# Cross-attention followed by a routed mixture-of-experts feed-forward layer

A Trainium2 kernel in raw Bass, and a series of changes to it. Each change is traced through the code, then its result is given.

Five engine programs run side by side and are ordered only by semaphore counts. Tokens pass in four chunks of 512 through normalisation, query projection, masked attention, output projection and routing, in the order of `STAGES`, and TensorE's small results alternate between two PSUM banks that `jobs` numbers. The routed rows go to the DRAM tensor `rows`; Pool then gathers each expert's tokens into `xg`. For expert after expert VectorE normalises into `gn`, TensorE transposes, ScalarE copies into `gT`, two matmul layers run around a Gelu, and VectorE adds the bias, multiplies by the gate and adds the residual before Pool scatters the rows to the output. The slots of `gn` and `gT` alternate with the parity of the expert, and the counts `t_full` and `h_full` guard their reuse.

## The inputs

The reference program's inputs, by name, type and shape:

~~~text
x: float32 [2, 1024, 256]
ctx_1024: float32 [2, 154, 256]
mask_BxSxS2_bk0: bool [2, 1024, 154]
L0_xattn_Wq: float32 [256, 256]
L0_xattn_Wkv: float32 [256, 512]
L0_xattn_Wproj: float32 [256, 256]
L0_xattn_bproj: float32 [256]
L0_ffn_router_w: float32 [8, 256]
L0_ffn_w1: float32 [8, 256, 1024]
L0_ffn_b1: float32 [8, 1024]
L0_ffn_w2: float32 [8, 1024, 256]
L0_ffn_b2: float32 [8, 256]
~~~

## The kernel

This version passes the check below. Parts that the changes do not touch are left out, as marked.

~~~python
from contextlib import ExitStack
import concourse.bass as bass
from concourse import mybir
F32 = mybir.dt.float32
F32R = mybir.dt.float32r
BF16 = mybir.dt.bfloat16
I32 = mybir.dt.int32
U8 = mybir.dt.uint8
ALU = mybir.AluOpType
ACT = mybir.ActivationFunctionType
AX_X = mybir.AxisListType.X
P = 128
NEG = -1.0e30
EPS = 1e-5
HEADS = 16
STAGES = [
    ("proj", 0), ("keys", 0), ("mask", 0), ("scan", 0), ("proj", 1), ("mask", 1), ("small", 0),
    ("mix", 0), ("keys", 1), ("proj", 2), ("mask", 2), ("fold", 0),
    ("mix", 1), ("proj", 3), ("mask", 3), ("fold", 1),
    ("mix", 2), ("fold", 2), ("mix", 3), ("fold", 3), ("route", 3), ("assign", 0),
]
ROUTE_AT = 8
class Count:
    def __init__(self, engine, semaphore):
        self.engine, self.semaphore, self.n = engine, semaphore, 0
    def up(self, instruction):
        instruction.then_inc(self.semaphore, 1)
        self.n += 1
    def settle(self):
        self.engine.wait_ge(self.semaphore, self.n)
def small_jobs(tiles):
    jobs = []
    for stage, c in STAGES:
        if stage == "proj":
            jobs += [(("xT", c, k), "act") for k in range(2)] + [(("q", c, k), "dve") for k in range(2)]
        if stage == "keys":
            jobs += [(("ctxT", c), "act"), (("k", c, 0), "dve"), (("k", c, 1), "dve"), (("v", c), "dve"), (("vr", c), "dve")]
        if stage == "mask":
            jobs += [(("maskT", c), "act")]
        if stage == "scan":
            jobs += [(("max", c), "act")]
        if stage == "small":
            jobs += [(("rT",), "act"), (("b1T",), "act")]
        if stage == "mix":
            if c:
                jobs += route_jobs(c - 1, tiles)
            if c < 3:
                jobs += [(("max", c + 1), "act")]
        if stage == "fold":
            jobs += [(("fold", c, t), "dve") for t in range(tiles)]
        if stage == "route":
            jobs += route_jobs(c, tiles)
        if stage == "assign":
            jobs += [(("cum",), "dve"), (("slots",), "dve")]
    return jobs
def route_jobs(c, tiles):
    return [(("nT", c, t), "act") for t in range(tiles)] + [(("logits", c), "dve")]
def build(nc, x, ctx, mask, wq, wkv, wproj, bproj, router, w1, b1, w2, b2, out):
    B, N, D = x.shape
    M = ctx.shape[1]
    H = HEADS
    DH = D // H
    E, _, F = w1.shape
    KC = D // P
    HH = H // KC
    G = H // 2
    CH = 512
    NCH = B * N // CH
    PER_B = N // CH
    TT = CH // P
    T = B * N // P
    MR = M - P
    RP = 32
    MP = P + RP
    UN = 10
    AU = 5
    CAP = max(-(-3 * B * N // (2 * E)), 1)
    JT = CAP // P
    J = E * JT
    FC = F // P
    ROW = D + 4
    NTOK = B * N
    SCALE = float(DH) ** -0.5
    assert D == 256 and NCH == 4 and 0 < MR < RP and CAP % P == 0 and E % 2 == 0 and H * DH == D
    FAR = float(2 * NTOK)
    x_t = x.rearrange("b (t p) d -> p (b t) d", p=P)
    mask_t = mask.rearrange("b (t p) m -> p (b t) m", p=P)
    out_rows = out.rearrange("b n d -> (b n) d")
    out_t = out.rearrange("b (t p) d -> p (b t) d", p=P)
    rows = nc.dram_tensor("rows", [NTOK, ROW], F32, kind="Internal").ap()
    rows_t = rows.rearrange("(t p) d -> p t d", p=P)
    jobs = small_jobs(TT)
    job_at = {name: n for n, (name, _) in enumerate(jobs)}
    with ExitStack() as stack:
        def make(scope):
            def sb(name, shape, dt=F32):
                return scope.enter_context(nc.sbuf_tensor(name, shape, dt))
            return sb
        sb = make(stack)
        def sem(name):
            return stack.enter_context(nc.semaphore(name))
        bank = [stack.enter_context(nc.psum_tensor(f"bank{i}", [P, 512], F32)) for i in range(8)]
        a_bank, st_bank, o_bank, z_bank, small_bank = bank[0:2], bank[2:4], bank[4], bank[5], bank[6:8]
        t_bank, y_bank, h_bank = bank[0:2], bank[2:4], bank[4:8]
        ident = sb("ident", [P, P])
        xr = sb("xr", [P, T, ROW])
        b1T = sb("b1T", [P, E * FC])
# ... lines 108 to 179 left out
        over = sa("over", [P, T, JT])
        pslot = sa("pslot", [P, T])
        spare = negm[:, :, :].rearrange("p t m -> p (t m)")
        psel = spare[:, 0:T * P].rearrange("p (t m) -> p t m", t=T)
        what = spare[:, T * P:T * (P + 3 * J)].rearrange("p (t c j) -> p t c j", t=T, c=3)
        jsel = spare[:, T * (P + 3 * J):T * (P + 4 * J)].rearrange("p (t j) -> p t j", t=T)
        slots = sa("slots", [P, 3, J])
        attention.close()
        w1_sb.append(sb("w1_sb1", [P, KC, F]))
        w2_sb.append(sb("w2_sb1", [P, FC, D]))
        xg = sb("xg", [P, J, ROW])
        b2_sb = sb("b2_sb", [P, E, D])
        gn = sb("gn", [P, 2, JT, D])
        gT = sb("gT", [P, 2, KC, CAP])
        hT = sb("hT", [P, FC, CAP])
        y1 = sb("y1", [P, JT, D])
        l_x = [sem(f"l_x{c}") for c in range(NCH)]
        l_ctx, l_wq, l_mask, l_small = sem("l_ctx"), sem("l_wq"), sem("l_mask"), sem("l_small")
        l_ks = [sem(f"l_ks{b}") for b in range(B)]
        l_qs = [sem(f"l_qs{i}") for i in range(2)]
        l_max = [sem(f"l_max{i}") for i in range(2)]
        l_rows, l_out, l_b2 = sem("l_rows"), sem("l_out"), sem("l_b2")
        l_w = [sem(f"l_w{s}") for s in range(2)]
        l_gather = [sem(f"l_gather{s}") for s in range(2)]
        l_store = [sem(f"l_store{j}") for j in range(JT)]
        pool_step, dve_step = sem("pool_step"), sem("dve_step")
        consts_made, mask_made, xn_made, rstd_made, xb_made, kdlo_made = (
            sem("consts_made"), sem("mask_made"), sem("xn_made"), sem("rstd_made"), sem("xb_made"), sem("kdlo_made"))
        small_full, small_act, small_dve = sem("small_full"), sem("small_act"), sem("small_dve")
        scan_full, scan_read = sem("scan_full"), sem("scan_read")
        st_full, exp_done, pv_done, att_made = sem("st_full"), sem("exp_done"), sem("pv_done"), sem("att_made")
# ... lines 211 to 217 left out
        def unit_of(u):
            return (u // 4, u % 4) if u < 8 else (None, u - 8)
        def pv_batch_of(u):
            return min(u // 4, 2)
        def act_count(name):
            return sum(who == "act" for _, who in jobs[:job_at[name] + 1])
        def dve_count(name):
            return sum(who == "dve" for _, who in jobs[:job_at[name] + 1])
        def small(name):
            return small_bank[job_at[name] % 2]
        block = stack.enter_context(nc.Block())
        @block.sync
        def _(sp):
            def load_x(c):
                sp.dma_start(xr[:, c * TT:(c + 1) * TT, 0:D], x_t[:, c * TT:(c + 1) * TT, :]).then_inc(l_x[c], 16)
            def keys(b):
                for half in range(KC):
                    sp.wait_ge(kdhi_made, b * KC + half + 1)
# ... lines 236 to 238 left out
                    for gg in range(G // KC):
                        g = half * (G // KC) + gg
                        for blk, kd in enumerate((kd_hi, kd_hi, kd_lo)):
# ... lines 242 to 245 left out
                            rest = ks_rest[b][to, g, c0:c0 + 2 * RP].bitcast(F32).rearrange("p (a m) -> p a m", a=2)
                            sp.dma_start(rest, src[:, :, P:MP]).then_inc(l_ks[b], 16)
            def proj(c):
                sp.wait_ge(qlo_made, KC * (c + 1))
                if c >= 2:
                    sp.wait_ge(st_full, 2 * UN * (c - 1))
                else:
                    sp.wait_ge(consts_made, 1)
                for g in range(G):
                    half, gg = g // (G // KC), g % (G // KC)
                    for blk, q in enumerate((q_hi, q_lo, q_hi)):
                        sp.dma_start(qs[c % 2][32 * blk:32 * blk + 32, g, :].bitcast(F32),
                                     q[32 * gg:32 * gg + 32, half, :].bitcast(F32)).then_inc(l_qs[c % 2], 16)
            def maxima(c):
                sp.wait_ge(small_act, act_count(("max", c)))
                if c >= 2:
                    sp.wait_ge(st_full, 2 * UN * (c - 1))
                for g in range(G):
                    sp.dma_start(qs[c % 2][96:98, g, :].bitcast(F32),
                                 nmT[2 * g:2 * g + 2, :].bitcast(F32)).then_inc(l_max[c % 2], 16)
            def store_rows(c):
                sp.wait_ge(gate_made, c + 1)
                sl = slice(c * TT, (c + 1) * TT)
                sp.dma_start(rows_t[:, sl, :], xr[:, sl, :]).then_inc(l_rows, 16)
                sp.dma_start(out_t[:, sl, :], xr[:, sl, 0:D]).then_inc(l_out, 16)
            def load_expert(e, s):
                e_ = bass.ds(e, 1) if not isinstance(e, int) else slice(e, e + 1)
                sp.dma_start(w1_sb[s][:, :, :], w1[e_].rearrange("e (k p) f -> p (e k) f", p=P)).then_inc(l_w[s], 16)
                sp.dma_start(w2_sb[s][:, :, :], w2[e_].rearrange("e (k p) d -> p (e k) d", p=P)).then_inc(l_w[s], 16)
# ... lines 275 to 294 left out
                    maxima(c)
                if stage == "mix":
                    if c:
                        store_rows(c - 1)
                    if c < NCH - 1:
                        maxima(c + 1)
                if stage == "route":
                    store_rows(c)
            sp.wait_ge(tok_made, 1)
            sp.dma_start(b2_sb[:, :, :], b2.rearrange("(a e) d -> a e d", a=1).to_broadcast([P, E, D])).then_inc(l_b2, 16)
            load_expert(1, 1)
            with sp.Fori(1, E // 2) as it:
                for s in range(2):
                    sp.wait_ge(y_full, it * (2 * JT) + (s - 1) * JT)
                    load_expert(it * 2 + s, s)
        @block.gpsimd
        def _(pool):
            steps = Count(pool, pool_step)
            p = nc.gpsimd
            def make_consts():
                steps.up(p.memset(ident[:, :], 0.0))
                steps.up(p.memset(neghalf[:, :], -0.5))
                steps.settle()
                steps.up(p.affine_select(out=ident[:, :], in_=ident[:, :], compare_op=ALU.not_equal, fill=1.0,
                                         base=0, pattern=[[-1, P]], channel_multiplier=1))
                steps.up(p.memset(onesb[:, :], 1.0))
                steps.up(p.memset(headsel[:, :], 1.0))
                steps.up(p.memset(pairsel[:, :, :], 1.0))
                steps.settle()
                steps.up(p.tensor_copy(identb[:, :], ident[:, :]))
                steps.up(p.affine_select(out=trib[:, :], in_=onesb[:, :], compare_op=ALU.is_ge, fill=0.0,
# ... lines 326 to 328 left out
                steps.up(p.affine_select(out=pairsel[:, :, :], in_=pairsel[:, :, :], compare_op=ALU.is_equal, fill=0.0,
                                         base=-96, pattern=[[-1, 2], [0, P]], channel_multiplier=1))
                steps.settle()
                steps.up(p.affine_select(out=headsel[:, :], in_=headsel[:, :], compare_op=ALU.is_ge, fill=0.0,
                                         base=DH - 1, pattern=[[DH, HH]], channel_multiplier=-1))
                for t in (z_main, z_rest):
                    steps.up(p.memset(t[:, :, :], 0.0))
                steps.up(p.memset(ctxT[:, :, M:MP], 0.0))
                for t in v_main + v_rest:
                    steps.up(p.memset(t[:], 0.0))
                for t in ks_rest:
                    steps.up(p.memset(t[:].bitcast(F32), 0.0))
                for t in ks_main:
                    steps.up(p.memset(t[:].bitcast(F32), 0.0))
                for i in range(2):
                    steps.settle()
                    steps.up(p.memset(qs[i][96:P, :, :].bitcast(F32), 0.0))
                steps.settle()
                steps.up(p.memset(negm[:, :, P:], 0.0))
                steps.settle()
                for a in range(2):
                    steps.up(p.memset(z_main[:, a, DH * a:DH * a + DH], 1.0))
                for i in range(4):
                    steps.settle()
                    steps.up(p.memset(z_rest[32 * i:32 * i + MR + 1, i // 2, DH * (i % 2):DH * (i % 2) + DH], 1.0))
                steps.settle()
                p.memset(var2[:, :], 0.0).then_inc(consts_made, 1)
            def make_late_consts():
                steps.up(p.iota(lane[:, :], pattern=[[1, P]], base=0, channel_multiplier=0,
                                allow_small_or_imprecise_dtypes=True))
                steps.up(p.iota(part[:, :], pattern=[[0, 1]], base=0, channel_multiplier=1,
                                allow_small_or_imprecise_dtypes=True))
                steps.up(p.iota(tileno[:, :, :], pattern=[[1, T], [0, J]], base=0, channel_multiplier=0,
                                allow_small_or_imprecise_dtypes=True))
                steps.up(p.iota(first[:, :, :], pattern=[[0, TT], [-1, E]], base=E, channel_multiplier=0,
                                allow_small_or_imprecise_dtypes=True))
                steps.up(p.iota(ebase[:, :, :], pattern=[[0, T], [JT, E]], base=0, channel_multiplier=0,
                                allow_small_or_imprecise_dtypes=True))
                steps.up(p.memset(xr[:, :, D + 2:ROW], 0.0))
                steps.settle()
                p.memset(var2[:, :], 0.0).then_inc(consts_made, 1)
            def make_mask(c):
                sl = slice(c * TT, (c + 1) * TT)
                if c == 0:
                    pool.wait_ge(l_mask, 16)
                p.tensor_scalar(negm[:, sl, 0:P], mask_sb[:, sl, 0:P], NEG, None, ALU.mult)
                for i in range(4):
                    ins = p.tensor_scalar(negm[:, sl, P + RP * i:P + RP * i + MR], mask_sb[:, sl, P:M], NEG, None, ALU.mult)
                ins.then_inc(mask_made, 1)
            def proj(c):
                pool.wait_ge(stats_made, c + 1)
                steps.up(p.tensor_scalar(var[:, :], mv[:, :, 1], EPS, None, ALU.add))
                steps.settle()
                steps.up(p.tensor_tensor(rstd[:, :], var[:, :], neghalf[:, :], ALU.pow))
                steps.settle()
                if c:
                    pool.wait_ge(small_full, job_at[("xT", c - 1, KC - 1)] + 1)
                for t in range(TT):
                    ins = p.tensor_scalar(xn[:, t, :], xr[:, c * TT + t, 0:D], mv[:, t, 0:1], rstd[:, t:t + 1],
# ... lines 388 to 391 left out
                if c == 1:
                    make_mask(1)
                    make_mask(2)
                    make_mask(3)
                    pool.wait_ge(l_small, 64)
                for cc in {0: [], 1: [0, 1], 2: [2], 3: [3]}[c]:
                    pool.wait_ge(xn_made, cc + 1)
                    for t in range(cc * TT, (cc + 1) * TT):
                        ins = p.tensor_tensor(xr[:, t, 0:D], xr[:, t, 0:D], bp_sb[:, :], ALU.add)
                    ins.then_inc(xb_made, 1)
            def keys(b):
                for half in range(KC):
                    pool.wait_ge(klo_made, b * KC + half + 1)
                    if b:
                        pool.wait_ge(l_ks[b - 1], 16 * 6 * G)
                    ins = p.tensor_tensor(kd_lo[:, half], k_lo[:, half, :].bitcast(F32).unsqueeze(1).to_broadcast([P, HH, MP]),
                                          headsel[:, :].unsqueeze(2).to_broadcast([P, HH, MP]), ALU.mult)
                    ins.then_inc(kdlo_made, 1)
            def fold(c):
                sl = slice(c * TT, (c + 1) * TT)
                pool.wait_ge(x1_made, c + 1)
                steps.up(p.tensor_scalar(var2[:, :], xr[:, sl, D + 1], EPS, None, ALU.add))
                steps.settle()
                p.tensor_tensor(xr[:, sl, D + 1], var2[:, :], neghalf[:, :], ALU.pow).then_inc(rstd_made, 1)
            make_consts()
            for stage, c in STAGES:
# ... lines 418 to 423 left out
                if stage == "fold":
                    fold(c)
            pool.wait_ge(tok_made, 1)
            pool.wait_ge(l_rows, 16 * NCH)
            def gather(e):
                if e >= 2:
                    pool.wait_ge(l_gather[e % 2], 16 * JT * (e // 2))
                for j in range(JT * e, JT * (e + 1)):
                    p.indirect_dma_start(xg[:, j, :], None, rows, bass.IndirectOffsetOnAxis(ap=tok_load[:, j:j + 1], axis=0),
                                         bounds_check=NTOK - 1, oob_is_err=False).then_inc(l_gather[e % 2], 16)
            gather(0)
            gather(1)
            pool.wait_ge(l_out, 16 * NCH)
            for e in range(E):
                if e + 2 < E:
                    gather(e + 2)
                for j in range(JT):
                    pool.wait_ge(y_made, JT * (e + 1) + j + 1)
                    p.indirect_dma_start(out_rows, bass.IndirectOffsetOnAxis(ap=tok_store[:, JT * e + j:JT * e + j + 1], axis=0),
                                         xg[:, JT * e + j, 0:D], None, bounds_check=NTOK - 1, oob_is_err=False).then_inc(l_store[j], 16)
            for j in range(JT):
                pool.wait_ge(l_store[j], 16 * E)
        @block.tensor
        def _(pe):
            mm, tr = nc.tensor.matmul, nc.tensor.transpose
            def open_small(name):
                n = job_at[name]
                if n >= 2:
                    before = jobs[n - 2][0]
                    if jobs[n - 2][1] == "act":
                        pe.wait_ge(small_act, act_count(before))
                    else:
                        pe.wait_ge(small_dve, dve_count(before))
                return small(name)
            def proj(c):
                pe.wait_ge(xn_made, c + 1)
                if c == 0:
# ... lines 461 to 466 left out
                if c == 0:
                    pe.wait_ge(l_wq, 16)
                pe.wait_ge(small_act, act_count(("xT", c, KC - 1)))
                for half in range(KC):
                    ps = open_small(("q", c, half))
                    for k in range(KC):
                        ins = mm(ps[:, :], wq_sb[:, k, half * P:(half + 1) * P], xT[:, k, :], start=(k == 0), stop=(k == KC - 1))
                    ins.then_inc(small_full, 1)
            def keys(b):
                if b == 0:
                    pe.wait_ge(l_ctx, 48)
# ... lines 478 to 481 left out
                ins.then_inc(small_full, 1)
                pe.wait_ge(small_act, act_count(("ctxT", b)))
                for half in range(KC):
                    ps = open_small(("k", b, half))
# ... lines 486 to 496 left out
            def turn_mask(c):
                pe.wait_ge(mask_made, c + 1)
                ps = open_small(("maskT", c))[:, :].bitcast(BF16)
                for t in range(TT):
                    for r in range(2):
                        ins = tr(ps[:, r * CH + t * P:r * CH + (t + 1) * P], negm[:, c * TT + t, r * P:(r + 1) * P], identb[:, :])
                ins.then_inc(small_full, 1)
            def scan(c, i):
                t, u = divmod(i, AU)
                n = c * TT * AU + i
# ... lines 507 to 526 left out
            def maxima(c):
                pe.wait_ge(max_made, c + 1)
                ps = open_small(("max", c))
                for t in range(TT):
                    ins = tr(ps[0:H, t * P:(t + 1) * P], mxx[:, t, :], ident[:, :])
                ins.then_inc(small_full, 1)
            def scores(c, i):
# ... lines 534 to 536 left out
                if i == 0:
                    pe.wait_ge(l_qs[c % 2], 16 * 3 * G * (c // 2 + 1))
                    pe.wait_ge(l_max[c % 2], 16 * G * (c // 2 + 1))
                    pe.wait_ge(small_act, act_count(("maskT", c)))
                    if c % PER_B == 0:
                        pe.wait_ge(l_ks[b], 16 * 6 * G)
# ... lines 543 to 603 left out
            def fold(c):
                pe.wait_ge(att_made, 2 * c + 2)
                if c == 0:
                    pe.wait_ge(l_small, 64)
                for t in range(TT):
                    ps = open_small(("fold", c, t))
                    for k in range(KC):
                        ins = mm(ps[:, 0:D], att[:, k, t * P:(t + 1) * P], wp_sb[:, k, :], start=(k == 0), stop=(k == KC - 1))
                    ins.then_inc(small_full, 1)
            def turn_small():
                pe.wait_ge(l_small, 64)
                ps = open_small(("rT",))
                for k in range(KC):
                    ins = tr(ps[:, k * E:(k + 1) * E], r_sb[:, k * P:(k + 1) * P], ident[0:E, 0:E])
                ins.then_inc(small_full, 1)
                ps = open_small(("b1T",))
                tr(ps[:, 0:E * FC], b1_sb[:, :], ident[0:E * FC, 0:E * FC]).then_inc(small_full, 1)
# ... lines 621 to 656 left out
            def turn(e, s):
                for j in range(JT):
                    if j == 0:
                        pe.wait_ge(gn_made, e + 1)
                    pe.wait_ge(gT_made, JT * e + j + 1)
                    ps = t_bank[(JT * s + j) % 2]
                    for k in range(KC):
                        ins = tr(ps[:, k * P:(k + 1) * P], gn[:, s, j, k * P:(k + 1) * P], ident[:, :])
                    ins.then_inc(t_full, 1)
            def expert(it, s, last):
                e = it * 2 + s
                pe.wait_ge(l_w[s], it * 32 + 32)
                pe.wait_ge(gT_made, e * JT + (JT + 2))
                for f in range(FC):
                    pe.wait_ge(h_made, e * FC + (f + 1))
                    ps = h_bank[f % 4]
                    for k in range(KC):
                        ins = mm(ps[:, 0:CAP], w1_sb[s][:, k, f * P:(f + 1) * P], gT[:, s, k, :], start=(k == 0), stop=(k == KC - 1))
                    ins.then_inc(h_full, 1)
                if not last:
                    turn(e + 1, 1 - s)
                for j in range(JT):
                    if j == 0:
                        pe.wait_ge(h_made, e * FC + (FC + 4))
                    pe.wait_ge(y_read, e * JT + (j + 1))
                    ps = y_bank[(JT * s + j) % 2]
                    for f in range(FC):
                        ins = mm(ps[:, 0:D], hT[:, f, j * P:(j + 1) * P], w2_sb[s][:, f, :], start=(f == 0), stop=(f == FC - 1))
                    ins.then_inc(y_full, 1)
# ... lines 686 to 692 left out
        def _(act):
            a = nc.scalar
            def full(name):
                act.wait_ge(small_full, job_at[name] + 1)
                return small(name)
            def proj(c):
                if c:
                    act.wait_ge(small_full, job_at[("q", c - 1, KC - 1)] + 1)
                for k in range(KC):
                    ps = full(("xT", c, k))
                    a.activation(xT[:, k, :], ps[:, :], ACT.Copy).then_inc(small_act, 1)
                for half in range(KC):
                    ps = full(("q", c, half))
                    if c and half == 0:
                        act.wait_ge(scan_full, TT * AU * c)
                        act.wait_ge(l_qs[(c - 1) % 2], 16 * 3 * G * ((c - 1) // 2 + 1))
                        act.wait_ge(qlo_made, KC * c)
                    a.activation(q_hi[:, half, :], ps[:, :], ACT.Copy).then_inc(qhi_made, 1)
            def keys(b):
                ps = full(("ctxT", b))
                if b:
                    act.wait_ge(small_full, job_at[("vr", b - 1)] + 1)
                a.activation(ctxT[:, :, 0:M], ps[:, 0:KC * MP].rearrange("p (k m) -> p k m", k=KC)[:, :, 0:M],
                             ACT.Copy).then_inc(small_act, 1)
                for half in range(KC):
                    ps = full(("k", b, half))
                    if b:
                        act.wait_ge(kdhi_made, KC * b)
                        act.wait_ge(klo_made, KC * b)
                    a.activation(k_hi[:, half, :], ps[:, 0:MP], ACT.Copy).then_inc(khi_made, 1)
            def turn_mask(c):
                ps = full(("maskT", c))
                if c >= 2:
                    act.wait_ge(st_full, 2 * UN * (c - 1))
                a.activation(maskT[c % 2][:, :, :].rearrange("p r n -> p (r n)"), ps[:, :].bitcast(BF16), ACT.Copy).then_inc(small_act, 1)
            def maxima(c):
                ps = full(("max", c))
                if c:
                    act.wait_ge(l_max[(c - 1) % 2], 16 * G * ((c - 1) // 2 + 1))
                a.activation(nmT[:, :], ps[0:H, :], ACT.Copy, scale=-1.0).then_inc(small_act, 1)
            def exponentials(c, i):
                n = 2 * UN * c + i
                hf, u = divmod(n, UN)
                act.wait_ge(st_full, n + 1)
                if hf:
                    act.wait_ge(pv_done, 3 * (hf - 1) + pv_batch_of(u) + 1)
                a.activation(pt[:, n % UN, :], st_bank[n % 2][:, :], ACT.Exp, scale=SCALE).then_inc(exp_done, 1)
            def route(c):
                for t in range(TT):
                    ps = full(("nT", c, t))
                    if c and t == 0:
                        act.wait_ge(small_full, job_at[("logits", c - 1)] + 1)
                    a.activation(xn2T[:, t, :, :].rearrange("p k n -> p (k n)"), ps[:, 0:D], ACT.Copy).then_inc(small_act, 1)
                act.wait_ge(below_made, c + 1)
                a.activation(lex[:, :, :], below[:, :, :], ACT.Exp).then_inc(lex_made, 1)
            for stage, c in STAGES:
# ... lines 749 to 756 left out
                if stage == "small":
                    ps = full(("rT",))
                    a.activation(rT[:, :, :].rearrange("p k e -> p (k e)"), ps[:, 0:KC * E], ACT.Copy).then_inc(small_act, 1)
                    ps = full(("b1T",))
                    a.activation(b1T[:, :], ps[:, 0:E * FC], ACT.Copy).then_inc(small_act, 1)
                if stage == "mix":
                    for i in range(2 * UN):
                        exponentials(c, i)
                        if c and i == ROUTE_AT:
                            route(c - 1)
                    if c < NCH - 1:
                        maxima(c + 1)
                if stage == "route":
                    route(c)
            def turned(e, s):
                for j in range(JT):
                    act.wait_ge(t_full, JT * e + j + 1)
                    if j == 0 and not (isinstance(e, int) and e == 0):
                        act.wait_ge(h_full, e * FC)
                    a.activation(gT[:, s, :, j * P:(j + 1) * P], t_bank[(JT * s + j) % 2][:, 0:D].rearrange("p (k n) -> p k n", k=KC),
                                 ACT.Copy).then_inc(gT_made, 1)
            def expert(it, s, last):
                e = it * 2 + s
                for f in range(FC):
                    act.wait_ge(h_full, e * FC + (f + 1))
                    a.activation(hT[:, f, :], h_bank[f % 4][:, 0:CAP], ACT.Gelu, bias=b1T[:, bass.ds(e * FC + f, 1)]
                                 if not isinstance(e, int) else b1T[:, e * FC + f:e * FC + f + 1]).then_inc(h_made, 1)
                if not last:
                    turned(e + 1, 1 - s)
            act.sem_inc(h_made, 4)
            act.sem_inc(gT_made, 2)
            turned(0, 0)
            with act.Fori(0, E // 2 - 1) as it:
                expert(it, 0, False)
# ... lines 791 to 794 left out
        def _(dve):
            steps = Count(dve, dve_step)
            v = nc.vector
            def full(name):
                dve.wait_ge(small_full, job_at[name] + 1)
                return small(name)
            def proj(c):
                dve.wait_ge(l_x[c], 16)
                if c:
# ... lines 804 to 810 left out
                for half in range(KC):
# ... lines 812 to 817 left out
                    dve.engine_nop().then_inc(small_dve, 1)
            def keys(b):
                for half in range(KC):
                    ps = full(("k", b, half))
                    dve.wait_ge(khi_made, KC * b + half + 1)
                    if b:
                        dve.wait_ge(kdlo_made, KC * b)
                    v.tensor_tensor(k_lo[:, half, :], ps[:, 0:MP], k_hi[:, half, :].bitcast(F32), ALU.subtract).then_inc(klo_made, 1)
                    dve.wait_ge(klo_made, KC * b + half + 1)
                    dve.engine_nop().then_inc(small_dve, 1)
# ... lines 828 to 832 left out
                    v.tensor_tensor(kd_hi[:, half], k_hi[:, half, :].bitcast(F32).unsqueeze(1).to_broadcast([P, HH, MP]),
                                    headsel[:, :].unsqueeze(2).to_broadcast([P, HH, MP]), ALU.mult).then_inc(kdhi_made, 1)
                ps = full(("v", b))
                to = v_main[b][:, :, :].rearrange("p (g a) c -> p g a c", a=2)
# ... lines 837 to 845 left out
                ins.then_inc(small_dve, 1)
                dve.wait_ge(small_dve, dve_count(("vr", b)))
                dve.engine_nop().then_inc(v_made, 1)
            def selectors(b):
                for g in range(G):
                    steps.up(v.tensor_copy(ks_main[b][96:P, g, :, :], pairsel[96:P, :, :]))
                    c0 = 2 * RP * (g % 2)
                    steps.up(v.tensor_copy(ks_rest[b][96:P, g, c0:c0 + 2 * RP].rearrange("p (a m) -> p a m", a=2),
                                           pairsel[96:P, :, 0:RP]))
                steps.settle()
                dve.engine_nop().then_inc(sel_made, 1)
            def scan(c, i):
                t, u = divmod(i, AU)
                n = c * TT * AU + i
                dve.wait_ge(scan_full, n + 1)
                if i == 0 and c:
                    dve.wait_ge(max_made, c)
                if u < 4:
                    v.tensor_reduce(mx[:, t, 4 * u:4 * u + 4], a_bank[n % 2][:, :].rearrange("p (h m) -> p h m", h=4),
                                    AX_X, ALU.max).then_inc(scan_read, 1)
                else:
                    v.tensor_reduce(mxr[:, t, :], a_bank[n % 2][:, :].rearrange("p (h m) -> p h m", h=H),
                                    AX_X, ALU.max).then_inc(scan_read, 1)
            def maxima(c):
                dve.wait_ge(scan_read, TT * AU * (c + 1))
                if c:
                    dve.wait_ge(small_full, job_at[("max", c - 1)] + 1)
                v.tensor_tensor(mxx[:, :, :], mx[:, :, :], mxr[:, :, :], ALU.max).then_inc(max_made, 1)
            def divide(c, half):
                hf = 2 * c + half
                dve.wait_ge(pv_done, 3 * hf + 3)
                if half == 0 and c:
                    dve.wait_ge(small_full, job_at[("fold", c - 1, TT - 1)] + 1)
                if hf:
                    dve.wait_ge(att_made, hf)
                steps.up(v.reciprocal(rz[:, :], z_bank[:, :]))
                steps.settle()
                v.tensor_tensor(att[:, half, :], o_bank[:, :], rz[:, :], ALU.mult).then_inc(att_made, 1)
# ... lines 884 to 897 left out
            def route(c):
                sl = slice(c * TT, (c + 1) * TT)
                dve.wait_ge(rstd_made, c + 1)
                for t in range(TT):
                    tt = c * TT + t
                    if tt >= 2:
                        last = ("nT", (tt - 2) // TT, (tt - 2) % TT)
                        dve.wait_ge(small_full, job_at[last] + 1)
                    v.tensor_scalar(xn2[:, t % 2, :], xr[:, tt, 0:D], xr[:, tt, D:D + 1], xr[:, tt, D + 1:D + 2],
                                    ALU.subtract, ALU.mult).then_inc(xn2_made, 1)
# ... lines 908 to 911 left out
                v.tensor_copy(lg[:, :, :].rearrange("p t e -> p (t e)"), ps[:, 0:TT * E]).then_inc(small_dve, 1)
                dve.wait_ge(small_dve, dve_count(("logits", c)))
                steps.up(v.tensor_reduce(lmax[:, :], lg[:, :, :], AX_X, ALU.max))
                steps.settle()
# ... lines 916 to 931 left out
            def assign():
# ... lines 933 to 936 left out
                steps.up(v.tensor_tensor(ebs[:, :, :], ebase[:, :, :], onehot[:, :, :], ALU.mult))
                dve.wait_ge(small_dve, dve_count(("cum",)))
                steps.settle()
                steps.up(v.tensor_reduce(pos[:, :], cum[:, :, :], AX_X, ALU.add))
# ... lines 941 to 961 left out
                v.tensor_copy(slots[:, :, :].rearrange("p c j -> p (c j)"), ps[:, 0:3 * J]).then_inc(small_dve, 1)
                dve.wait_ge(small_dve, dve_count(("slots",)))
                steps.up(v.scalar_tensor_tensor(out=tok[:, :], in0=slots[:, 1, :], scalar=float(P), in1=slots[:, 0, :],
                                                op0=ALU.mult, op1=ALU.add))
# ... lines 966 to 994 left out
                        maxima(c + 1)
                    divide(c, 1)
                if stage == "fold":
                    fold(c)
                if stage == "route":
                    route(c)
                if stage == "assign":
                    assign()
            def at(t, e, j):
                return t[:, bass.ds(e * JT + j, 1), :] if not isinstance(e, int) else t[:, e * JT + j:e * JT + j + 1, :]
            def normalise(e, s, uses):
                for j in range(JT):
                    if j == 0:
                        dve.wait_ge(l_gather[s], uses * (16 * JT))
                        if not (isinstance(e, int) and e == 0):
                            dve.wait_ge(t_full, e * JT)
                    r = at(xg, e, j)
                    ins = v.tensor_scalar(gn[:, s, j, :], r[:, 0, 0:D], r[:, 0, D:D + 1], r[:, 0, D + 1:D + 2],
                                          ALU.subtract, ALU.mult)
                ins.then_inc(gn_made, 1)
            def expert(it, s, last):
                e = it * 2 + s
                if not last:
                    normalise(e + 1, 1 - s, it + (1 + s))
                for j in range(JT):
                    dve.wait_ge(y_full, e * JT + (j + 1))
                    dve.wait_ge(y_made, e * JT + (j + 1))
                    b2_e = b2_sb[:, bass.ds(e, 1), :] if not isinstance(e, int) else b2_sb[:, e:e + 1, :]
                    v.tensor_tensor(y1[:, j, :], y_bank[(JT * s + j) % 2][:, 0:D], b2_e[:, 0, :], ALU.add).then_inc(y_read, 1)
                    dve.wait_ge(y_read, e * JT + (j + 3))
                    r = at(xg, e, j)
                    v.scalar_tensor_tensor(out=r[:, 0, 0:D], in0=y1[:, j, :], scalar=r[:, 0, D + 2:D + 3], in1=r[:, 0, 0:D],
                                           op0=ALU.mult, op1=ALU.add).then_inc(y_made, 1)
            dve.sem_inc(y_read, 2)
            dve.sem_inc(y_made, JT)
            normalise(0, 0, 1)
            dve.wait_ge(l_b2, 16)
            with dve.Fori(0, E // 2 - 1) as it:
                expert(it, 0, False)
                expert(it, 1, False)
            expert(E // 2 - 1, 0, False)
            expert(E // 2 - 1, 1, True)
_INS = ['x', 'ctx_1024', 'mask_BxSxS2_bk0', 'L0_xattn_Wq', 'L0_xattn_Wkv', 'L0_xattn_Wproj', 'L0_xattn_bproj',
        'L0_ffn_router_w', 'L0_ffn_w1', 'L0_ffn_b1', 'L0_ffn_w2', 'L0_ffn_b2']
_OUTS = [((2, 1024, 256), 'float32')]
def kernel(**inputs):
    import numpy as _np
    import concourse.bacc as _bacc
    from concourse import mybir as _mybir
    from concourse.bass_utils import run_bass_kernel_spmd as _run
    nc = _bacc.Bacc("TRN2", target_bir_lowering=False, num_devices=1)
    arrays, args = {}, []
    for name in _INS:
        a = _np.ascontiguousarray(inputs[name])
        arrays[f"in_{name}_dram"] = a
        args.append(nc.dram_tensor(f"in_{name}_dram", a.shape, _mybir.dt.from_np(a.dtype), kind="ExternalInput").ap())
    for i, (shape, dtype) in enumerate(_OUTS):
        dt = _mybir.dt.from_np(_np.dtype(dtype))
        args.append(nc.dram_tensor(f"out_{i}_dram", shape, dt, kind="ExternalOutput").ap())
    build(nc, *args)
    r = _run(nc, [arrays], core_ids=[0])
    return r.results[0]["out_0_dram"]
~~~

## The check

Each version is built for the chip and then run in the instruction-level simulator with its race detector on. The run must end, and the outputs must be finite and agree with the reference within bounds. A version can fail by a data race (a PSUM bank conflict among them), a semaphore race, a deadlock, NaN or inf, wrong values, a read of memory that it has not written, or a refusal by the build. The simulator fills memory that was never written with NaN and refuses most reads of bytes that still belong to an earlier tile.

## Change 1, to the kernel above

~~~diff
--- before.py
+++ after.py
@@ -192,7 +192,8 @@
         gn = sb("gn", [P, 2, JT, D])
         gT = sb("gT", [P, 2, KC, CAP])
         hT = sb("hT", [P, FC, CAP])
-        y1 = sb("y1", [P, JT, D])
+        y1 = sb("y1", [P, D])
+        y2 = sb("y2", [P, JT, D])
         l_x = [sem(f"l_x{c}") for c in range(NCH)]
         l_ctx, l_wq, l_mask, l_small = sem("l_ctx"), sem("l_wq"), sem("l_mask"), sem("l_small")
         l_ks = [sem(f"l_ks{b}") for b in range(B)]
@@ -438,9 +439,9 @@
                 if e + 2 < E:
                     gather(e + 2)
                 for j in range(JT):
-                    pool.wait_ge(y_made, JT * (e + 1) + j + 1)
+                    pool.wait_ge(y_made, JT * e + j + 1)
                     p.indirect_dma_start(out_rows, bass.IndirectOffsetOnAxis(ap=tok_store[:, JT * e + j:JT * e + j + 1], axis=0),
-                                         xg[:, JT * e + j, 0:D], None, bounds_check=NTOK - 1, oob_is_err=False).then_inc(l_store[j], 16)
+                                         y2[:, j, :], None, bounds_check=NTOK - 1, oob_is_err=False).then_inc(l_store[j], 16)
             for j in range(JT):
                 pool.wait_ge(l_store[j], 16 * E)
         @block.tensor
@@ -771,8 +772,8 @@
             def turned(e, s):
                 for j in range(JT):
                     act.wait_ge(t_full, JT * e + j + 1)
-                    if j == 0 and not (isinstance(e, int) and e == 0):
-                        act.wait_ge(h_full, e * FC)
+                    if j == 0:
+                        act.wait_ge(h_full, (e - 1) * FC if not isinstance(e, int) else max(e - 1, 0) * FC)
                     a.activation(gT[:, s, :, j * P:(j + 1) * P], t_bank[(JT * s + j) % 2][:, 0:D].rearrange("p (k n) -> p k n", k=KC),
                                  ACT.Copy).then_inc(gT_made, 1)
             def expert(it, s, last):
@@ -1018,15 +1019,15 @@
                     normalise(e + 1, 1 - s, it + (1 + s))
                 for j in range(JT):
                     dve.wait_ge(y_full, e * JT + (j + 1))
-                    dve.wait_ge(y_made, e * JT + (j + 1))
+                    dve.wait_ge(y_made, e * JT + j)
                     b2_e = b2_sb[:, bass.ds(e, 1), :] if not isinstance(e, int) else b2_sb[:, e:e + 1, :]
-                    v.tensor_tensor(y1[:, j, :], y_bank[(JT * s + j) % 2][:, 0:D], b2_e[:, 0, :], ALU.add).then_inc(y_read, 1)
+                    v.tensor_tensor(y1[:, :], y_bank[(JT * s + j) % 2][:, 0:D], b2_e[:, 0, :], ALU.add).then_inc(y_read, 1)
                     dve.wait_ge(y_read, e * JT + (j + 3))
+                    dve.wait_ge(l_store[j], e * 16)
                     r = at(xg, e, j)
-                    v.scalar_tensor_tensor(out=r[:, 0, 0:D], in0=y1[:, j, :], scalar=r[:, 0, D + 2:D + 3], in1=r[:, 0, 0:D],
+                    v.scalar_tensor_tensor(out=y2[:, j, :], in0=y1[:, :], scalar=r[:, 0, D + 2:D + 3], in1=r[:, 0, 0:D],
                                            op0=ALU.mult, op1=ALU.add).then_inc(y_made, 1)
             dve.sem_inc(y_read, 2)
-            dve.sem_inc(y_made, JT)
             normalise(0, 0, 1)
             dve.wait_ge(l_b2, 16)
             with dve.Fori(0, E // 2 - 1) as it:
@@ -1046,6 +1047,8 @@
     arrays, args = {}, []
     for name in _INS:
         a = _np.ascontiguousarray(inputs[name])
+        if a.dtype == _np.bool_:
+            a = a.view(_np.uint8)
         arrays[f"in_{name}_dram"] = a
         args.append(nc.dram_tensor(f"in_{name}_dram", a.shape, _mybir.dt.from_np(a.dtype), kind="ExternalInput").ap())
     for i, (shape, dtype) in enumerate(_OUTS):
~~~

The change shrinks `y1` to one row block, writes expert results to a new `y2` that the scatter reads, shifts the `y_made` counts, loosens the `h_full` wait in `turned`, and views bool inputs as `uint8`. Two things are to be checked: whether each `y2[:, j, :]` is overwritten only after its earlier scatter has finished, and whether `gT[:, s]` is overwritten only after its last matmul reader.

VectorE runs `dve.wait_ge(l_store[j], e * 16)` before the `scalar_tensor_tensor` that writes `y2[:, j, :]` for expert e. Pool scatters block j once per expert and adds 16 to `l_store[j]`, so 16e means that the scatters of experts 0 to e − 1 have landed. With `y_made` starting at 0, Pool's `JT * e + j + 1` names exactly that write, and VectorE's `y_made, e * JT + j` keeps the single `y1` until its previous reader is done. Of VectorE's work each scatter needs only what comes earlier, so no circle forms and each overwrite is ordered.

Slot s of `gT` last served expert e − 2. The first-layer matmuls of experts 0 to e − 2 raise `h_full` to (e − 1)·FC, which is the new count, and the Trainium skill's page "TensorE: Matmul & The Clock Gate" has matmuls complete in program order. For experts 0 and 1 the count is 0 and the slot has had no matmul reader. The `uint8` view keeps every byte of a bool array, so the data is unchanged.

Verdict: it passes the check.

Result: the version passed the check.

## Change 2, on top of change 1

~~~diff
--- before.py
+++ after.py
@@ -308,6 +308,12 @@
                 for s in range(2):
                     sp.wait_ge(y_full, it * (2 * JT) + (s - 1) * JT)
                     load_expert(it * 2 + s, s)
+        def act_count(name):
+            return sum(who == "act" for _, who in jobs[:job_at[name] + 1])
+        def dve_count(name):
+            return sum(who == "dve" for _, who in jobs[:job_at[name] + 1])
+        def small(name):
+            return small_bank[job_at[name] % 2]
         @block.gpsimd
         def _(pool):
             steps = Count(pool, pool_step)
@@ -1008,7 +1014,7 @@
                     if j == 0:
                         dve.wait_ge(l_gather[s], uses * (16 * JT))
                         if not (isinstance(e, int) and e == 0):
-                            dve.wait_ge(t_full, e * JT)
+                            dve.wait_ge(t_full, (e - 1) * JT)
                     r = at(xg, e, j)
                     ins = v.tensor_scalar(gn[:, s, j, :], r[:, 0, 0:D], r[:, 0, D:D + 1], r[:, 0, D + 1:D + 2],
                                           ALU.subtract, ALU.mult)
~~~

The change repeats the definitions of `act_count`, `dve_count` and `small` before the gpsimd block and lowers the `t_full` wait in `normalise` by `JT`. Two things are to be checked: whether the repeated helpers return the same counts and banks for every engine, and whether `gn[:, s]` is overwritten only after the transposes of the expert that last used slot `s` have read it.

The three repeated bodies are word for word the earlier ones. They read `jobs`, `job_at` and `small_bank`, which `build` fills before either definition: `act_count` and `dve_count` count a prefix of `jobs`, and `small` takes `job_at[name] % 2`. Whichever of the two definitions an engine's program calls, the same name gives the same count and the same bank.

`normalise` for expert e writes `gn[:, s]`, where s is the parity of e, so the previous contents belong to expert e − 2. `turn` reads them in JT blocks, and each block's last transpose adds 1 to `t_full`; matmuls, transposes among them, complete in program order on TensorE. After experts 0 to e − 2 the count is (e − 1)·JT, which is the new wait. The transposes that `e * JT` covered beyond that are those of expert e − 1, and they read the other slot. For e = 1 the wait is for 0, and `gn[:, 1]` has had no transpose before. A smaller count is met sooner, so it can close no circle.

Verdict: it passes the check.

Result: the version passed the check.

## Change 3, on top of change 1

~~~diff
--- before.py
+++ after.py
@@ -772,8 +772,8 @@
             def turned(e, s):
                 for j in range(JT):
                     act.wait_ge(t_full, JT * e + j + 1)
-                    if j == 0:
-                        act.wait_ge(h_full, (e - 1) * FC if not isinstance(e, int) else max(e - 1, 0) * FC)
+                    if j == 0 and not (isinstance(e, int) and e == 0):
+                        act.wait_ge(h_full, e * FC)
                     a.activation(gT[:, s, :, j * P:(j + 1) * P], t_bank[(JT * s + j) % 2][:, 0:D].rearrange("p (k n) -> p k n", k=KC),
                                  ACT.Copy).then_inc(gT_made, 1)
             def expert(it, s, last):
@@ -1008,7 +1008,7 @@
                     if j == 0:
                         dve.wait_ge(l_gather[s], uses * (16 * JT))
                         if not (isinstance(e, int) and e == 0):
-                            dve.wait_ge(t_full, e * JT)
+                            dve.wait_ge(t_full, (e - 1) * JT)
                     r = at(xg, e, j)
                     ins = v.tensor_scalar(gn[:, s, j, :], r[:, 0, 0:D], r[:, 0, D:D + 1], r[:, 0, D + 1:D + 2],
                                           ALU.subtract, ALU.mult)
@@ -1047,8 +1047,6 @@
     arrays, args = {}, []
     for name in _INS:
         a = _np.ascontiguousarray(inputs[name])
-        if a.dtype == _np.bool_:
-            a = a.view(_np.uint8)
         arrays[f"in_{name}_dram"] = a
         args.append(nc.dram_tensor(f"in_{name}_dram", a.shape, _mybir.dt.from_np(a.dtype), kind="ExternalInput").ap())
     for i, (shape, dtype) in enumerate(_OUTS):
~~~

The change makes `turned` wait for `e * FC` on `h_full`, lowers the `t_full` wait in `normalise` by `JT`, and drops the bool-to-`uint8` view of the inputs. Two things are to be checked: whether `gn[:, s]` has been read by its earlier transposes before `normalise` rewrites it, and whether the tensor engine can reach the new `h_full` count without waiting on that `turned` call.

`turn` reads `gn[:, s, j, ...]` and adds 1 to `t_full` per block, JT per expert. The slot that `normalise` rewrites for expert e was last filled for expert e − 2, and experts 0 to e − 2 account for (e − 1)·JT, exactly the lowered wait. Expert e − 1, which `e * JT` also included, is read from the other slot. At e = 1 the wait is 0 and slot 1 has no earlier transposes, so no reader is overtaken.

`turned(e + 1, 1 - s)` now waits for `h_full` at (e + 1)·FC. ScalarE calls it after its Gelu loop for expert e, whose last wait, `e * FC + (f + 1)` with f = FC − 1, is that same count, so the new wait holds on arrival. TensorE reaches it in `expert` before `turn(e + 1, 1 - s)`, needing `gT_made` at `e * JT + (JT + 2)`, which is `turned` for expert e plus the 2 given in advance. Nothing there needs the later call. Without the `uint8` lines the input loop equals that of the kernel above.

Verdict: it passes the check.

Result: the version passed the check.

## Change 4, on top of change 1

~~~diff
--- before.py
+++ after.py
@@ -350,7 +350,6 @@
                 for a in range(2):
                     steps.up(p.memset(z_main[:, a, DH * a:DH * a + DH], 1.0))
                 for i in range(4):
-                    steps.settle()
                     steps.up(p.memset(z_rest[32 * i:32 * i + MR + 1, i // 2, DH * (i % 2):DH * (i % 2) + DH], 1.0))
                 steps.settle()
                 p.memset(var2[:, :], 0.0).then_inc(consts_made, 1)
@@ -1008,7 +1007,7 @@
                     if j == 0:
                         dve.wait_ge(l_gather[s], uses * (16 * JT))
                         if not (isinstance(e, int) and e == 0):
-                            dve.wait_ge(t_full, e * JT)
+                            dve.wait_ge(t_full, (e - 1) * JT)
                     r = at(xg, e, j)
                     ins = v.tensor_scalar(gn[:, s, j, :], r[:, 0, 0:D], r[:, 0, D:D + 1], r[:, 0, D + 1:D + 2],
                                           ALU.subtract, ALU.mult)
~~~

The change removes the `steps.settle()` before each `z_rest` memset of ones and lowers the `t_full` wait in `normalise` by `JT`. Two things are to be checked: whether the `z_rest` memsets of ones are disjoint from one another and ordered after the zeroing of `z_rest`, and whether `gn[:, s]` is rewritten only after the transposes that read its previous contents.

The `steps.settle()` after the `negm` memset waits for every Pool step so far, so the zeroing of `z_rest` has finished. The four memsets of ones cover partitions 32i to 32i + MR, and the assert has MR < RP = 32, so they share no byte with one another or with `z_main`.

Bytes do not decide here. The two `z_main` memsets cover 128 partitions from 0, and with the settle gone nothing waits for them before the `z_rest` memsets. The Trainium skill's page "GPSIMD Engine Reference" says that consecutive Pool instructions are no barrier between the Q7 cores. The race detector shares out an instruction among the cores from its first partition, sixteen each: in `z_main` partitions 32 to 47 are core 2's. The memset i = 0 starts at 0 and keeps those owners. The memset i = 1 starts at 32, so core 0 writes 32 to 47 while core 2 may still be writing there.

The wait `(e - 1) * JT` covers experts 0 to e − 2, the last user of that `gn` slot among them, and is sound. The unordered Pool writes are a data race.

Verdict: it fails with a data race.

Result: the version failed with a data race.

~~~text
RaceCondition: Serialization hazard (Pool instruction with Q7 core 2 writing SBUF partitions 32-47 then Pool instruction with Q7 core 0 writing SBUF partitions 32-47): the earlier instruction is Pool instruction #32 and engine Pool is only synchronized with Pool instructions through #30 when the current instruction issues; two Q7 cores both reading, or both writing, the same 16 SBUF partitions at the same time can corrupt data and hang the Pool engine (seen on trn2 hardware). Make the Pool engine wait for the earlier instruction's completion before it issues the current one.
Earlier instruction:
I-396 :  PL Memset out=[dt.float32@z_main_set+48:[[64, 128], [1, 16]]] mode=Const constant=1065353216  update:S[pool_step]++1
Current instruction:
[cut]
~~~

## Change 5, on top of change 1

~~~diff
--- before.py
+++ after.py
@@ -1008,7 +1008,7 @@
                     if j == 0:
                         dve.wait_ge(l_gather[s], uses * (16 * JT))
                         if not (isinstance(e, int) and e == 0):
-                            dve.wait_ge(t_full, e * JT)
+                            dve.wait_ge(t_full, (e - 1) * JT)
                     r = at(xg, e, j)
                     ins = v.tensor_scalar(gn[:, s, j, :], r[:, 0, 0:D], r[:, 0, D:D + 1], r[:, 0, D + 1:D + 2],
                                           ALU.subtract, ALU.mult)
@@ -1047,8 +1047,6 @@
     arrays, args = {}, []
     for name in _INS:
         a = _np.ascontiguousarray(inputs[name])
-        if a.dtype == _np.bool_:
-            a = a.view(_np.uint8)
         arrays[f"in_{name}_dram"] = a
         args.append(nc.dram_tensor(f"in_{name}_dram", a.shape, _mybir.dt.from_np(a.dtype), kind="ExternalInput").ap())
     for i, (shape, dtype) in enumerate(_OUTS):
~~~

The change lowers the `t_full` wait in `normalise` from `e * JT` to `(e - 1) * JT` and passes bool inputs on without a `uint8` view. Two things are to be checked: whether the lower count still covers every transpose that read `gn[:, s]` for its previous expert, and whether the mask array arrives in a dtype that `from_np` and the mask load accept.

In `turn`, `gn[:, s, j, ...]` is the transposes' input, and `ins.then_inc(t_full, 1)` sits on the last transpose of each block, so an expert adds JT. TensorE completes its matmuls and transposes in program order, so that increment also stands for the block's first transpose. Two slots alternate by parity: `normalise` for expert e replaces expert e − 2. The count after experts 0 to e − 2 is (e − 1)·JT, the new wait. With e = 2 it is JT, all of expert 0; with e = 1 it is 0, and slot 1 has not been transposed yet. The JT blocks left out of the wait belong to expert e − 1 and read the other slot.

The removed lines renamed the dtype of a bool array and left its bytes alone. Without them the loop is line for line that of the kernel above: `from_np(a.dtype)` receives the array's own dtype, and `mask_t` rearranges the same B, N, M shape. That kernel passes the check with this input path, so the mask reaches `make_mask` in an accepted form.

Verdict: it passes the check.

Result: the version passed the check.

## Change 6, on top of change 5

~~~diff
--- before.py
+++ after.py
@@ -342,15 +342,12 @@
                 for t in ks_main:
                     steps.up(p.memset(t[:].bitcast(F32), 0.0))
                 for i in range(2):
-                    steps.settle()
                     steps.up(p.memset(qs[i][96:P, :, :].bitcast(F32), 0.0))
-                steps.settle()
                 steps.up(p.memset(negm[:, :, P:], 0.0))
                 steps.settle()
                 for a in range(2):
                     steps.up(p.memset(z_main[:, a, DH * a:DH * a + DH], 1.0))
                 for i in range(4):
-                    steps.settle()
                     steps.up(p.memset(z_rest[32 * i:32 * i + MR + 1, i // 2, DH * (i % 2):DH * (i % 2) + DH], 1.0))
                 steps.settle()
                 p.memset(var2[:, :], 0.0).then_inc(consts_made, 1)
@@ -1047,6 +1044,8 @@
     arrays, args = {}, []
     for name in _INS:
         a = _np.ascontiguousarray(inputs[name])
+        if a.dtype == _np.bool_:
+            a = a.view(_np.uint8)
         arrays[f"in_{name}_dram"] = a
         args.append(nc.dram_tensor(f"in_{name}_dram", a.shape, _mybir.dt.from_np(a.dtype), kind="ExternalInput").ap())
     for i, (shape, dtype) in enumerate(_OUTS):
~~~

The change removes the `steps.settle()` calls around the `qs` memsets and before each `z_rest` memset of ones, and restores the `uint8` view of bool inputs. Two things are to be checked: whether the `qs` and `negm` memsets touch no bytes of a memset still unsettled, and whether the `z_rest` memsets of ones are disjoint from one another and follow the settled zeroing.

The `qs`, `negm` and `ks_main` memsets write separate tensors, so no byte is written twice. The last `steps.settle()` before them stands ahead of the `headsel` `affine_select`; the memsets from `z_main` to `ks_main` are all still unsettled when the first `qs` memset issues.

The last `ks_main` memset covers 128 partitions from 0, while `qs[i][96:P, :, :]` starts at 96. The race detector gives Q7 cores sixteen partitions each, counted from an instruction's first, so partitions 96 to 111 are core 6's in `ks_main` and core 0's in `qs[0]`. By the Trainium skill's page "GPSIMD Engine Reference" a core starts the next instruction once its own share is done. Core 0 can therefore write 96 to 111 while core 6 is still writing them: a data race on the first `qs` memset.

The `z_rest` memsets of ones are disjoint and follow the settled zeroing, yet i = 1, starting at 32, meets the unsettled `z_main` memsets in the same way. `negm`, starting at 0, meets the unsettled `qs` memsets likewise. Both come later in Pool's order. The `uint8` view changes no byte.

Verdict: it fails with a data race.

Result: the version failed with a data race.

~~~text
RaceCondition: Serialization hazard (Pool instruction with Q7 core 6 writing SBUF partitions 96-111 then Pool instruction with Q7 core 0 writing SBUF partitions 96-111): the earlier instruction is Pool instruction #27 and engine Pool is only synchronized with Pool instructions through #15 when the current instruction issues; two Q7 cores both reading, or both writing, the same 16 SBUF partitions at the same time can corrupt data and hang the Pool engine (seen on trn2 hardware). Make the Pool engine wait for the earlier instruction's completion before it issues the current one.
Earlier instruction:
I-387 :  PL Memset out=[dt.float32@ks_main1_set:[[2048, 128], [1, 2048]]] mode=Const constant=0  update:S[pool_step]++1
Current instruction:
[cut]
~~~

## Change 7, on top of change 5

~~~diff
--- before.py
+++ after.py
@@ -1008,7 +1008,7 @@
                     if j == 0:
                         dve.wait_ge(l_gather[s], uses * (16 * JT))
                         if not (isinstance(e, int) and e == 0):
-                            dve.wait_ge(t_full, (e - 1) * JT)
+                            dve.wait_ge(t_full, e * JT)
                     r = at(xg, e, j)
                     ins = v.tensor_scalar(gn[:, s, j, :], r[:, 0, 0:D], r[:, 0, D:D + 1], r[:, 0, D + 1:D + 2],
                                           ALU.subtract, ALU.mult)
~~~

The change raises the `t_full` wait in `normalise` from `(e - 1) * JT` to `e * JT`. Two things are to be checked: whether the tensor engine can bring `t_full` to that count without depending on the `normalise` call that waits for it, and whether the count covers every transpose that read `gn[:, s]` before `normalise` overwrites it.

`normalise` for expert e now waits for e·JT on `t_full`, the transposes of experts 0 to e − 1. For e ≥ 2, TensorE calls `turn(e - 1)` within `expert(e - 2)` ahead of that expert's second-layer matmuls. VectorE has already waited for `y_full` at (e − 1)·JT in its own `expert(e - 2)`, and matmuls complete in program order, so the count is there when VectorE arrives. For e = 1 the count is JT: `turn` for expert 0 needs `gn_made` at 1, given by `normalise(0, 0, 1)` earlier on VectorE, and `gT_made` up to JT, which is 2 from `sem_inc` plus copies of `turned(0, 0)`. Those copies wait for `t_full` at j + 1 and `h_full` at 0. None of them depends on the waiting call.

The slot being overwritten last held expert e − 2, whose transposes are within the first (e − 1)·JT counts. The wait for e·JT contains these and adds expert e − 1, which reads the other slot. Every reader of the old contents has finished before the write.

Verdict: it passes the check.

Result: the version passed the check.

## Change 8, on top of change 5

~~~diff
--- before.py
+++ after.py
@@ -439,9 +439,9 @@
                 if e + 2 < E:
                     gather(e + 2)
                 for j in range(JT):
-                    pool.wait_ge(y_made, JT * e + j + 1)
+                    pool.wait_ge(y_made, JT * (e + 1) + j + 1)
                     p.indirect_dma_start(out_rows, bass.IndirectOffsetOnAxis(ap=tok_store[:, JT * e + j:JT * e + j + 1], axis=0),
-                                         y2[:, j, :], None, bounds_check=NTOK - 1, oob_is_err=False).then_inc(l_store[j], 16)
+                                         xg[:, JT * e + j, 0:D], None, bounds_check=NTOK - 1, oob_is_err=False).then_inc(l_store[j], 16)
             for j in range(JT):
                 pool.wait_ge(l_store[j], 16 * E)
         @block.tensor
@@ -1047,6 +1047,8 @@
     arrays, args = {}, []
     for name in _INS:
         a = _np.ascontiguousarray(inputs[name])
+        if a.dtype == _np.bool_:
+            a = a.view(_np.uint8)
         arrays[f"in_{name}_dram"] = a
         args.append(nc.dram_tensor(f"in_{name}_dram", a.shape, _mybir.dt.from_np(a.dtype), kind="ExternalInput").ap())
     for i, (shape, dtype) in enumerate(_OUTS):
~~~

The change makes the scatter read `xg` instead of `y2`, raises its `y_made` wait by `JT`, and restores the `uint8` view of bool inputs. Two things are to be checked: whether the increments of `y_made` reach the awaited count for every expert, the last included, and whether `xg[:, JT * e + j, 0:D]` holds the finished expert result when the scatter reads it.

Pool's scatter for expert 0, block 0 now waits for `y_made` at JT·(0 + 1) + 0 + 1 = JT + 1. The version it starts from has no `dve.sem_inc(y_made, JT)`, so `y_made` starts at 0 and gains 1 per `scalar_tensor_tensor`. Over all experts it reaches E·JT, while the last scatter asks for E·JT + JT.

The circle closes sooner. In expert 0 VectorE waits for `l_store[j]` at 0, passes, and leaves `y_made` at JT. In expert 1, block 0, it writes `y1` and then waits for `l_store[0]` at 1·16. Only Pool's scatters of block 0 add to `l_store[0]`, and the first stands behind Pool's wait for JT + 1. The next increment of `y_made` stands behind VectorE's wait. Pool waits for VectorE, VectorE for Pool, and the other engines park behind them.

As for `xg`, the result goes to `y2`, so `xg[:, JT * e + j, 0:D]` still holds the gathered row: a second fault, wrong output. No scatter ever issues, so the deadlock comes first.

Verdict: it deadlocks.

Result: the version deadlocked.

~~~text
DeadlockException: Deadlock detected!
simulate(): machine quiescent with 5 timeline(s) still parked — deadlock:
  Core 0: PL waits for DVE, DVE waits for PL.
  The program has branches, so an instruction said to be still to come may never run.
  Core 0: PL is stuck at I-555 (RegisterMove, just before kernel.py:443): y_made (Sem165) is 3 and must be >= 4. DVE I-3485 (TensorScalarPtr, kernel.py:1028) adds 1 on each pass of its loop, and DVE is stuck in that loop at I-3769; 11 more instructions would add to it.
  Core 0: DVE is stuck at I-3769 (FusedRegOps, just before kernel.py:1028): l_store0 (Sem121) is 0 and must be >= 16. PL I-556 (DMACopy, kernel.py:443) would add 16, but comes 1 instruction after I-555, where PL is stuck; 7 more instructions would add to it.
[cut]
~~~
